# A change to a kernel

A Trainium2 kernel in Tile for eight cores. Each change is traced through the code before it is run; then its result is given, and at the end why.

## The inputs

From the reference program:

~~~python
kernel_name = 'mk_prb_d1_jaxref_r8_894094'
~~~

The reference program's inputs, by name, type and shape, before any split over the cores:

~~~text
L0_attn_x: bfloat16 [16, 512, 128]
L0_attn_Wq: bfloat16 [16, 64, 128]
L0_attn_bq: bfloat16 [16, 64]
L0_attn_Wk: bfloat16 [16, 64, 128]
L0_attn_bk: bfloat16 [16, 64]
L0_attn_Wv: bfloat16 [16, 64, 128]
L0_attn_bv: bfloat16 [16, 64]
L0_attn_proj: bfloat16 [1024, 128]
L0_ffn_W: bfloat16 [128, 128]
L0_ffn_Wp: bfloat16 [32, 128]
L0_ffn_bp: bfloat16 [32]
L0_ffn_sim: bfloat16 [32, 4]
L0_ffn_temp: bfloat16 [1]
L0_ffn_Wd0: bfloat16 [1, 128]
L0_ffn_Wu0: bfloat16 [128, 1]
L0_ffn_Wd1: bfloat16 [2, 128]
L0_ffn_Wu1: bfloat16 [128, 2]
L0_ffn_Wd2: bfloat16 [4, 128]
L0_ffn_Wu2: bfloat16 [128, 4]
L0_ffn_Wd3: bfloat16 [8, 128]
L0_ffn_Wu3: bfloat16 [128, 8]
~~~

## The kernel

This version passes the check below.

~~~python
import itertools
from contextlib import ExitStack
import concourse.bass as bass
import concourse.tile as tile
from concourse import mybir
from concourse.libnrt import (
    PhysicalAddress,
    get_dma_mask_from_physical,
    logical_to_physical_core_id,
)
from concourse.masks import make_identity
F32 = mybir.dt.float32
BF16 = mybir.dt.bfloat16
ACT = mybir.ActivationFunctionType
ALU = mybir.AluOpType
AX = mybir.AxisListType
NB = 2
S = 512
E = 128
H = 16
NP = 8
NG = 4
NJ = 4
CLAMP_MAX = 4.605170185988092
OFF = [0, 512, 896, 1152]
LEN = [512, 384, 256, 128]
def input_shard_spec():
    return {"L0_attn_x": (("core_a", "core_b", "hbm"), None, None)}
def kernel(tc: tile.TileContext, ins: dict, outs: list) -> None:
    nc = tc.nc
    out = outs[0]
    with ExitStack() as es:
        pool = lambda name, bufs: es.enter_context(tc.sbuf_pool(name=name, bufs=bufs))
        psum = lambda name, bufs: es.enter_context(tc.psum_pool(name=name, bufs=bufs))
        Kernel(
            tc, nc, ins, out, pool("const", 1), pool("work", 2), pool("ptp", 3),
            psum("ps_sc", 2), psum("ps_m", 4),
        ).run()
class Kernel:
    def __init__(self, tc, nc, ins, out, const, work, ptp, ps_sc, ps_m):
        self.tc, self.nc, self.ins, self.out = tc, nc, ins, out
        self.const, self.work, self.ptp = const, work, ptp
        self.ps_sc, self.ps_m = ps_sc, ps_m
    def ct(self, shape, dt, name):
        return self.const.tile(shape, dt, name=name)
    def ms(self, shape, dt, name):
        return self.ps_m.tile(shape, dt, name=name, tag="m")
    def evac(self, out, in_, eng, bias=None):
        nc = self.nc
        if eng == "s":
            if bias is None:
                nc.scalar.copy(out=out, in_=in_)
            else:
                nc.scalar.activation(out=out, in_=in_, func=ACT.Identity, bias=bias)
        elif bias is None:
            nc.vector.tensor_copy(out=out, in_=in_)
        else:
            nc.vector.tensor_scalar(out=out, in0=in_, scalar1=bias, scalar2=None, op0=ALU.add)
    def load(self):
        nc, ins, ct = self.nc, self.ins, self.ct
        self.own = [ct([128, 2, E], BF16, f"own{i}") for i in range(NG)]
        self.recv = [ct([128, 7, 2 * E], BF16, f"recv{i}") for i in range(NG)]
        self.x = ct([128, NB, NJ, E], BF16, "x")
        self.wq = ct([128, NP, E], BF16, "wq")
        self.wk = ct([128, NP, E], BF16, "wk")
        self.wv = ct([128, NP, E], BF16, "wv")
        self.pj = ct([128, 16, E], BF16, "pj")
        self.wo = ct([128, E], BF16, "wo")
        self.bqv = ct([32, 2, 64], BF16, "bqv")
        self.wpd = ct([47, E], BF16, "wpd")
        self.usb = ct([128, NJ, 32], BF16, "usb")
        self.sim = ct([32, 4], BF16, "sim")
        self.bp = ct([32, 1], BF16, "bp")
        self.sim_b = ct([128, 4, 32], BF16, "sim_b")
        self.tmp_c = ct([128, 1], BF16, "tmp_c")
        wrr = lambda n: ins[n][:, :, :].flatten().rearrange("(i p e) -> p i e", p=128, e=E)
        def load_x(b):
            nc.sync.dma_start(
                out=self.x[:, b], in_=ins["L0_attn_x"][b].rearrange("(j p) e -> p j e", p=128)
            )
        def halves(eng, dst, n, g):
            eng.dma_start(out=dst[:, 4 * g : 4 * g + 4], in_=wrr(n)[:, 4 * g : 4 * g + 4])
        load_x(0)
        halves(nc.scalar, self.wq, "L0_attn_Wq", 0)
        halves(nc.sync, self.wk, "L0_attn_Wk", 0)
        for r, n in ((0, "L0_attn_bq"), (16, "L0_attn_bv")):
            nc.scalar.dma_start(
                out=self.bqv[r : r + 16], in_=ins[n][:, :].unsqueeze(1).to_broadcast([H, 2, 64])
            )
        self.eps = ct([128, 1], F32, "eps")
        nc.vector.memset(self.eps[:], 1e-5)
        self.zero = ct([128, 512], BF16, "zero")
        nc.vector.memset(self.zero[:], 0.0)
        self.rec = ct([128, NB * NP, 2, NJ], F32, "rec")
        self.mhalf = ct([128, 12], F32, "mhalf")
        nc.vector.memset(self.mhalf[:], -0.5)
        self.warm = ct([128, 1], F32, "warm")
        nc.scalar.activation(out=self.warm[:], in_=self.eps[:], func=ACT.Sqrt)
        self.ident = ct([128, 128], BF16, "ident")
        make_identity(nc, self.ident[:])
        nc.gpsimd.memset(self.usb[:], 0.0)
        halves(nc.sync, self.wv, "L0_attn_Wv", 0)
        load_x(1)
        halves(nc.sync, self.wq, "L0_attn_Wq", 1)
        halves(nc.sync, self.wk, "L0_attn_Wk", 1)
        nc.sync.dma_start(out=self.wpd[0:32, :], in_=ins["L0_ffn_Wp"][:, :])
        nc.sync.dma_start(
            out=self.sim_b[:].rearrange("p k r -> p (k r)"),
            in_=ins["L0_ffn_sim"][:, :].flatten().partition_broadcast(128),
        )
        nc.sync.dma_start(out=self.sim[:], in_=ins["L0_ffn_sim"][:, :])
        nc.sync.dma_start(out=self.bp[:], in_=ins["L0_ffn_bp"][:].unsqueeze(1))
        nc.sync.dma_start(out=self.tmp_c[:], in_=ins["L0_ffn_temp"][:].partition_broadcast(128))
        halves(nc.sync, self.wv, "L0_attn_Wv", 1)
        r0 = 0
        for i, r in enumerate((1, 2, 4, 8)):
            nc.sync.dma_start(
                out=self.wpd[32 + r0 : 32 + r0 + r, :], in_=ins[f"L0_ffn_Wd{i}"][:, :]
            )
            nc.gpsimd.dma_start(
                out=self.usb[:, 0, r0 : r0 + r], in_=ins[f"L0_ffn_Wu{i}"][:, :]
            )
            r0 += r
        for two in range(2):
            nc.sync.dma_start(
                out=self.pj[64 * two : 64 * two + 64],
                in_=ins["L0_attn_proj"][:, :].rearrange("(m d) e -> d m e", d=64),
            )
        nc.sync.dma_start(out=self.wo[:], in_=ins["L0_ffn_W"][:, :])
    def constants(self):
        nc, ct = self.nc, self.ct
        self.perm = ct([128, 128], BF16, "perm")
        nc.gpsimd.tensor_copy(
            out=self.perm[:].rearrange("p (m i) -> p m i", i=8),
            in_=self.ident[:].rearrange("p (i m) -> p m i", m=16),
        )
        self.V = ct([128, NB, NJ, H, 65], BF16, "V")
        for b in range(NB):
            nc.gpsimd.memset(self.V[:, b, :, :, 64:65], 8.0)
        self.st = ct([128, NB * NJ, 6], F32, "st")
        self.mv = ct([128, NB * NJ, 2], F32, "mv")
        self.rstd = ct([128, NB * NJ], F32, "rstd")
        self.xn = ct([128, NB, NJ, E], BF16, "xn")
        self.xnT = ct([128, NB, S], BF16, "xnT")
        self.xT = ct([128, NB, S], BF16, "xT")
        self.wqT = ct([128, NP * 128], BF16, "wqT")
        self.wkT = ct([128, NP * 128], BF16, "wkT")
        self.wvT = ct([128, NP * 128], BF16, "wvT")
        self.bq_f = ct([128, NP], F32, "bq_f")
        self.woT = ct([128, E], BF16, "woT")
        self.mT = ct([128, 47], BF16, "mT")
        self.QT = ct([128, NB, NP, S], BF16, "QT")
        self.KT = ct([128, NB, NP, S], BF16, "KT")
    def ln(self, b, eng):
        nc, st, mv, rstd = self.nc, self.st, self.mv, self.rstd
        ks = slice(b * NJ, (b + 1) * NJ)
        for j in range(NJ):
            nc.vector.bn_stats(out=st[:, b * NJ + j, :], in_=self.x[:, b, j, :])
            if b and j == 1:
                yield
        yield
        for j in range(NJ):
            nc.vector.bn_aggr(out=mv[:, b * NJ + j, :], in_=st[:, b * NJ + j, :])
        if b == 0:
            sd = self.work.tile([128, NJ], F32, name="sd")
            nc.scalar.activation(out=sd[:], in_=mv[:, ks, 1], func=ACT.Sqrt, bias=self.eps[:])
            nc.vector.reciprocal(out=rstd[:, ks], in_=sd[:])
            nc.scalar.activation(out=self.warm[:], in_=self.eps[:], func=ACT.Exp)
        else:
            ve = self.work.tile([128, NJ], F32, name="ve")
            nc.vector.tensor_scalar(
                out=ve[:], in0=mv[:, ks, 1], scalar1=1e-5, scalar2=None, op0=ALU.add
            )
            nc.gpsimd.tensor_tensor(
                out=rstd[:, ks], in0=ve[:], in1=self.mhalf[:, 0:NJ], op=ALU.pow
            )
            yield
            yield
        for j in range(NJ):
            k = b * NJ + j
            eng.tensor_scalar(
                out=self.xn[:, b, j, :], in0=self.x[:, b, j, :], scalar1=mv[:, k, 0:1],
                scalar2=rstd[:, k : k + 1], op0=ALU.subtract, op1=ALU.mult,
            )
            if b and j == 1:
                yield
        if b:
            yield
            self.xtrans(self.xn, self.xnT, 1, "v")
    def xtrans(self, src, dst, b, eng):
        t = self.ms([128, S], BF16, "xt")
        for j in range(NJ):
            self.nc.tensor.transpose(t[:, j * 128 : (j + 1) * 128], src[:, b, j, :], self.ident[:])
        self.evac(dst[:, b, :], t[:], eng)
    def biases(self):
        nc = self.nc
        t = self.ms([128, 32], BF16, "bt")
        nc.tensor.transpose(
            t[:], self.bqv[:].rearrange("h two d -> h (two d)"), self.ident[0:32, 0:32]
        )
        self.bT = self.ct([128, 32], BF16, "bT")
        nc.vector.tensor_copy(out=self.bT[:], in_=t[:])
        for two in range(2):
            hs = slice(64 * two, 64 * two + 64)
            nc.vector.tensor_copy(
                out=self.bq_f[hs, :].rearrange("p (g q) -> p g q", g=2),
                in_=self.bT[hs, 0:16].rearrange("p (g r) -> p g r", g=2)[:, :, 4 * two : 4 * two + 4],
            )
    def wtrans(self, w, wT, g, eng, paired=True):
        t = self.ms([128, 512], BF16, "wt")
        for i in range(4):
            self.nc.tensor.transpose(
                t[:, i * 128 : (i + 1) * 128], w[:, 4 * g + i, :], self.ident[:]
            )
        dst = wT[:, g * 512 : (g + 1) * 512]
        if paired:
            self.evac(
                dst.rearrange("e (q two d) -> e two q d", two=2, q=4),
                t[:].rearrange("e (two q d) -> e two q d", two=2, q=4), eng,
            )
        else:
            self.evac(dst, t[:], eng)
    def qproj(self, b, p, eng):
        t = self.ms([128, 512], F32, "qp")
        self.nc.tensor.matmul(
            t[:], lhsT=self.wqT[:, p * 128 : (p + 1) * 128], rhs=self.xnT[:, b, :], start=True,
            stop=True,
        )
        self.evac(self.QT[:, b, p, :], t[:], eng, bias=self.bq_f[:, p : p + 1])
    def kproj(self, b, p, eng):
        t = self.ms([128, 512], F32, "kp")
        self.nc.tensor.matmul(
            t[:], lhsT=self.wkT[:, p * 128 : (p + 1) * 128], rhs=self.xnT[:, b, :], start=True,
            stop=True,
        )
        self.evac(self.KT[:, b, p, :], t[:], eng)
    def vproj(self, b, j, g, eng):
        t = self.ms([128, 512], F32, "vp")
        self.nc.tensor.matmul(
            t[:], lhsT=self.xnT[:, b, j * 128 : (j + 1) * 128],
            rhs=self.wvT[:, g * 512 : (g + 1) * 512], start=True, stop=True,
        )
        self.evac(
            self.V[:, b, j, g * 8 : (g + 1) * 8, 0:64], t[:].rearrange("p (h d) -> p h d", d=64),
            eng,
        )
    def small(self):
        nc, ct = self.nc, self.ct
        t = self.ms([128, 128], BF16, "wot")
        nc.tensor.transpose(t[:], self.wo[:], self.ident[:])
        self.evac(self.woT[:], t[:], "v")
        for j in range(1, NJ):
            nc.gpsimd.tensor_copy(out=self.usb[:, j, :], in_=self.usb[:, 0, :])
        yield
        self.ubig = ct([128, NJ, E], BF16, "ubig")
        nc.gpsimd.memset(self.ubig[:], 0.0)
        yield
        ut = self.ms([128, 128], BF16, "ut")
        nc.tensor.transpose(ut[:], self.usb[:].rearrange("p j r -> p (j r)"), self.ident[:])
        yield
        for j in range(NJ):
            self.evac(self.ubig[32 * j : 32 * j + 32, j, :], ut[32 * j : 32 * j + 32, :], "v")
        self.bvx = ct([128, NP, 32], BF16, "bvx")
        for two in range(2):
            hs = slice(64 * two, 64 * two + 64)
            for g in range(2):
                h0 = 16 + 8 * g + 4 * two
                nc.gpsimd.tensor_copy(
                    out=self.bvx[hs, 4 * g : 4 * g + 4, :],
                    in_=self.bT[hs, h0 : h0 + 4].unsqueeze(2).to_broadcast([64, 4, 32]),
                )
            yield
        cb = self.ms([128, E], F32, "cb")
        for m in range(16):
            nc.tensor.matmul(
                cb[:], lhsT=self.ident[:], rhs=self.pj[:, m, :], start=(m == 0), stop=(m == 15)
            )
            if m % 4 == 3:
                yield
        self.pjs = ct([128, E], BF16, "pjs")
        nc.vector.tensor_scalar(
            out=self.pjs[:], in0=cb[:], scalar1=0.125, scalar2=None, op0=ALU.mult
        )
    def score(self, c):
        nc = self.nc
        k, i = divmod(c, 3)
        b, p = divmod(k, NP)
        ts = ((0,), (1,), (2, 3))[i]
        if i == 0:
            self.pt[k] = self.ptp.tile([128, 2, 1408], BF16, name="pt")
        pt = self.pt[k]
        sc = self.ps_sc.tile([128, 2, 512], F32, name="sc", tag="sc")
        n = sum(LEN[t] for t in ts)
        o = 0
        for t in ts:
            for h in range(2):
                nc.tensor.matmul(
                    sc[:, h, o : o + LEN[t]],
                    lhsT=self.KT[64 * h : 64 * h + 64, b, p, t * 128 : (t + 1) * 128],
                    rhs=self.QT[64 * h : 64 * h + 64, b, p, t * 128 : 512],
                    start=(o == 0), stop=True, skip_group_check=True,
                )
            o += LEN[t]
        nc.scalar.activation(
            out=pt[:, :, OFF[ts[0]] : OFF[ts[0]] + n], in_=sc[:, :, 0:n], func=ACT.Exp,
            scale=0.125,
        )
        if i < 2:
            d = pt[:, :, OFF[i] : OFF[i] + 128]
            pattern = [[0, 2], [1, 128]]
        else:
            d = pt[:, :, OFF[2] : OFF[2] + 512].rearrange("p h (a c) -> p h a c", a=2)
            d = d[:, :, :, 0:128]
            pattern = [[0, 2], [0, 2], [1, 128]]
        nc.gpsimd.affine_select(
            out=d, in_=d, pattern=pattern, compare_op=ALU.is_ge, fill=0.0, base=0,
            channel_multiplier=-1,
        )
    def attend(self, k):
        nc = self.nc
        b, p = divmod(k, NP)
        pt = self.pt.pop(k)
        zs = self.zs[k] = self.work.tile([128, NJ, 2, 64], BF16, name="zs")
        for h in range(2):
            z = self.ms([128, 260], F32, "z")
            for j in range(NJ):
                for t in range(j + 1):
                    c = OFF[t] + (j - t) * 128
                    nc.tensor.matmul(
                        z[:, 65 * j : 65 * j + 65], lhsT=pt[:, h, c : c + 128],
                        rhs=self.V[:, b, t, 8 * (p // 4) + 4 * h + p % 4, :],
                        start=(j == 0 and t == 0), stop=(t == j), skip_group_check=True,
                    )
            zv = z[:].rearrange("p (j c) -> p j c", c=65)
            rec = self.rec[:, k, h, :]
            nc.vector.reciprocal(out=rec, in_=zv[:, :, 64])
            nc.vector.tensor_tensor(
                out=zs[:, :, h, :], in0=zv[:, :, 0:64],
                in1=rec.unsqueeze(2).to_broadcast([128, NJ, 64]), op=ALU.mult,
            )
    def turn(self, k):
        nc = self.nc
        zs = self.zs.pop(k)
        p = k % NP
        if p % 4 == 0:
            self.ztS[k // 4] = self.work.tile([128, 16, 4, 32], BF16, name="ztS")
        ztS = self.ztS[k // 4]
        zt = self.ms([128, S], BF16, "zt")
        for j in range(NJ):
            nc.tensor.transpose(
                zt[:, j * 128 : (j + 1) * 128], zs[:, j].rearrange("p h d -> p (h d)"),
                self.perm[:],
            )
        nc.vector.tensor_copy(
            out=ztS[:, :, p % 4, :].rearrange("p m (j i) -> p j m i", i=8),
            in_=zt[:].rearrange("p (j m i) -> p j m i", m=16, i=8),
        )
    def project_base(self, i):
        nc = self.nc
        b, g = divmod(i, 2)
        ops = self.ops[i] = [self.ms([128, E], F32, "op") for _ in range(2)]
        for two in range(2):
            j = 2 * g + two
            nc.tensor.matmul(
                ops[two][:], lhsT=self.xnT[:, b, j * 128 : (j + 1) * 128], rhs=self.woT[:],
                start=True, stop=False,
            )
            nc.tensor.matmul(
                ops[two][:], lhsT=self.gT[:, b, :], rhs=self.ubig[:, j, :], start=False,
                stop=False,
            )
    def project(self, i, part):
        nc = self.nc
        b, g = divmod(i, 2)
        ops, ztS = self.ops[i], self.ztS[i]
        hs = [slice(0, 64), slice(64, 128)]
        if part == 0:
            for two in range(2):
                nc.tensor.matmul(
                    ops[two][:],
                    lhsT=self.bvx[hs[two], 4 * g : 4 * g + 4, :].rearrange("p q i -> p (q i)"),
                    rhs=self.pjs[hs[two], :], start=False, stop=False,
                )
        for m in range(8 * part, 8 * part + 8):
            for two in range(2):
                nc.tensor.matmul(
                    ops[two][:],
                    lhsT=ztS[hs[two], m].rearrange("p q i -> p (q i)"),
                    rhs=self.pj[hs[two], m, :], start=False, stop=(m == 15),
                )
        if part == 1:
            for two in range(2):
                nc.vector.tensor_tensor(
                    out=self.own[i][:, two, :], in0=ops[two][:],
                    in1=self.x[:, b, 2 * g + two, :], op=ALU.add,
                )
    def run(self):
        tc, nc = self.tc, self.nc
        self.pt, self.zs, self.ztS, self.ops = {}, {}, {}, {}
        self.load()
        self.constants()
        engines = {
            mybir.EngineType.PE, mybir.EngineType.Activation, mybir.EngineType.DVE,
            mybir.EngineType.Pool,
        }
        with tc.collective(
            replica_groups=[list(range(8))], shared_outs=[r[:] for r in self.recv], sems=NG
        ) as cc:
            with tc.manual_schedule(engines=engines):
                self.prologue()
                self.loop(cc)
    def prologue(self):
        nc = self.nc
        for _ in range(9):
            t = self.ps_sc.tile([128, 2, 512], F32, name="sc", tag="sc")
            nc.tensor.matmul(
                t[:, 0, :], lhsT=self.zero[:, 0:128], rhs=self.zero[:], start=True, stop=True
            )
        for _ in self.ln(0, nc.vector):
            pass
        self.wtrans(self.wq, self.wqT, 0, "s")
        self.wtrans(self.wk, self.wkT, 0, "s")
        self.xtrans(self.xn, self.xnT, 0, "v")
        self.biases()
        self.kproj(0, 0, "s")
        self.qproj(0, 0, "v")
    def loop(self, cc):
        tc, nc = self.tc, self.nc
        n_units = NB * NP
        steps = 3 * n_units // 2
        fill = {n: [] for n in range(-1, steps + 8)}
        late = {n: [] for n in range(-1, steps + 8)}
        def q(n, k, eng):
            fill[n].append(lambda: self.qproj(*divmod(k, NP), eng))
        def kk(n, k, eng):
            fill[n].append(lambda: self.kproj(*divmod(k, NP), eng))
        def v(n, b, j, g, eng):
            fill[n].append(lambda: self.vproj(b, j, g, eng))
        def at(n, f, *a):
            fill[n].append(lambda: f(*a))
        kk(0, 1, "s"), q(0, 1, "v")
        at(0, self.wtrans, self.wv, self.wvT, 0, "v", False)
        v(1, 0, 0, 0, "s"), v(1, 0, 1, 0, "v")
        v(1, 0, 2, 0, "s"), v(1, 0, 3, 0, "v")
        kk(2, 2, "s"), q(2, 2, "v")
        kk(3, 3, "s"), q(3, 3, "v")
        at(4, self.wtrans, self.wk, self.wkT, 1, "v")
        at(4, self.wtrans, self.wq, self.wqT, 1, "v")
        kk(5, 4, "s"), q(5, 4, "v")
        at(5, self.wtrans, self.wv, self.wvT, 1, "v", False)
        kk(6, 5, "s"), q(6, 5, "v")
        v(6, 0, 0, 1, "s"), v(7, 0, 1, 1, "v")
        v(7, 0, 2, 1, "s"), v(7, 0, 3, 1, "v")
        for k in range(6, n_units):
            n = (3 * k) // 2 - 1
            kk(n, k, "s"), q(n, k, "v")
        for j in range(NJ):
            v(10 + j, 1, j, 0, "sv"[j % 2])
            v(16 + j, 1, j, 1, "sv"[j % 2])
        chain = itertools.chain
        back = [
            chain(self.ln(1, nc.vector), self.small()),
            chain(self.router_w(), self.router_x(0), self.router_x(1), self.router_g()),
        ]
        def pump():
            for t in list(back):
                if next(t, self) is self:
                    back.remove(t)
        def step(now):
            n = now
            if n < steps:
                self.score(2 * n)
                self.score(2 * n + 1)
            for f in late[n]:
                f()
            if n >= 1:
                pump()
            for i, f in enumerate(fill[n]):
                f()
                if n >= 1:
                    pump()
            for k in range(n_units):
                if (3 * k + 2) // 2 + 2 == n:
                    self.turn(k)
                    if k % 4 == 3:
                        n = max(n, 11)
                        at(n + 1, self.project_base, k // 4)
                        late[n + 2].append(lambda i=k // 4: self.project(i, 0))
                        late[n + 3].append(lambda i=k // 4: self.project(i, 1))
                        late[n + 3].append(
                            lambda i=k // 4: exchange(
                                tc, nc, cc, i, self.own, self.recv, self.out
                            )
                        )
            n = now
            for k in range(n_units):
                if (3 * k + 2) // 2 + 1 == n:
                    self.attend(k)
            if n >= 1:
                pump()
        for n in range(steps + 6):
            step(n)
    def router_w(self):
        nc, ct = self.nc, self.ct
        t = self.ms([128, 47], BF16, "mt")
        nc.tensor.transpose(t[:], self.wpd[:], self.ident[0:47, 0:47])
        self.evac(self.mT[:], t[:], "v")
        ws = ct([128, 4], F32, "ws")
        self.bpx = bpx = ct([32, 128], BF16, "bpx")
        nc.vector.tensor_copy(out=bpx[:], in_=self.bp[:].to_broadcast([32, 128]))
        ones = ct([128, 128], BF16, "ones")
        nc.vector.memset(ones[:], 1.0 / E)
        yield
        t = self.ms([128, 8], F32, "wsp")
        nc.tensor.matmul(
            t[:, 0:4], lhsT=self.wpd[0:32, :], rhs=self.sim[:], start=True, stop=True,
            skip_group_check=True,
        )
        nc.tensor.matmul(
            t[:, 4:8], lhsT=bpx[:], rhs=self.sim[:], start=False, stop=True,
            skip_group_check=True,
        )
        self.bs = ct([128, 4], F32, "bs")
        nc.vector.tensor_copy(out=ws[:], in_=t[:, 0:4])
        nc.vector.tensor_copy(out=self.bs[:], in_=t[:, 4:8])
        yield
        def split(src, name):
            parts = ct([128, 3, 4], BF16, name)
            res = src
            for i in range(3):
                nc.vector.tensor_copy(out=parts[:, i], in_=res[:])
                if i < 2:
                    nxt = ct([128, 4], F32, f"{name}{i}")
                    nc.vector.tensor_tensor(
                        out=nxt[:], in0=res[:], in1=parts[:, i], op=ALU.subtract
                    )
                    res = nxt
            return parts
        w3 = split(ws, "w3")
        yield
        yield
        t = self.ms([128, 4], F32, "wmp")
        for i in range(3):
            nc.tensor.matmul(t[:], lhsT=ones[:], rhs=w3[:, i], start=(i == 0), stop=(i == 2))
        wc = ct([128, 4], F32, "wc")
        nc.vector.tensor_tensor(out=wc[:], in0=ws[:], in1=t[:], op=ALU.subtract)
        yield
        self.wc3 = split(wc, "c3")
        yield
        simr = self.sim_b[:].rearrange("p k r -> p (k r)").rearrange("p (r k) -> p k r", k=4)
        s2 = ct([128, 4, 32], F32, "s2")
        nc.vector.tensor_tensor(out=s2[:], in0=simr, in1=simr, op=ALU.mult)
        self.n2 = ct([128, 12], F32, "n2")
        nc.vector.tensor_reduce(out=self.n2[:, 8:12], in_=s2[:], axis=AX.X, op=ALU.add)
        self.tsc = ct([128, 1], F32, "tsc")
        nc.vector.tensor_scalar(
            out=self.tsc[:], in0=self.tmp_c[:], scalar1=CLAMP_MAX, scalar2=None, op0=ALU.min
        )
        yield
        nc.scalar.activation(out=self.tsc[:], in_=self.tsc[:], func=ACT.Exp)
        yield
    def router_x(self, b):
        nc, ct = self.nc, self.ct
        if b == 0:
            self.num = ct([128, NB * NJ, 4], F32, "num")
            self.dn = ct([128, NB * NJ, 15], F32, "dn")
        ks = slice(b * NJ, (b + 1) * NJ)
        self.xtrans(self.x, self.xT, b, "v")
        yield
        yield
        t = self.ms([128, NJ, 51], F32, "lp")
        for j in range(NJ):
            tok = slice(j * 128, (j + 1) * 128)
            nc.tensor.matmul(
                t[:, j, 0:47], lhsT=self.xnT[:, b, tok], rhs=self.mT[:], start=(j == 0),
                stop=False, skip_group_check=True,
            )
            nc.tensor.matmul(
                t[:, j, 0:32], lhsT=self.bpx[:], rhs=self.ident[0:32, 0:32], start=False,
                stop=True, skip_group_check=True,
            )
            for i in range(3):
                nc.tensor.matmul(
                    t[:, j, 47:51], lhsT=self.xT[:, b, tok], rhs=self.wc3[:, i], start=False,
                    stop=(i == 2), skip_group_check=True,
                )
            if j == 1:
                yield
        yield
        sq = ct([128, NJ, 32], F32, f"sq{b}")
        nc.scalar.activation(out=sq[:], in_=t[:, :, 0:32], func=ACT.Square)
        nc.vector.tensor_copy(out=self.dn[:, ks], in_=t[:, :, 32:47])
        nc.vector.tensor_tensor(
            out=self.num[:, ks], in0=t[:, :, 47:51],
            in1=self.rstd[:, ks].unsqueeze(2).to_broadcast([128, NJ, 4]), op=ALU.mult,
        )
        yield
        nc.vector.tensor_reduce(out=self.n2[:, ks], in_=sq[:], axis=AX.X, op=ALU.add)
    def router_g(self):
        nc, ct, K8 = self.nc, self.ct, NB * NJ
        nc.vector.tensor_scalar(
            out=self.n2[:], in0=self.n2[:], scalar1=1e-24, scalar2=None, op0=ALU.max
        )
        yield
        rn = ct([128, 12], F32, "rn")
        for i in range(3):
            r = slice(4 * i, 4 * i + 4)
            nc.gpsimd.tensor_tensor(
                out=rn[:, r], in0=self.n2[:, r], in1=self.mhalf[:, r], op=ALU.pow
            )
            yield
        yield
        sn = ct([128, 4], F32, "sn")
        nc.vector.tensor_scalar(
            out=sn[:], in0=rn[:, 8:12], scalar1=self.tsc[:], scalar2=None, op0=ALU.mult
        )
        l2 = ct([128, K8, 4], F32, "l2")
        vtt = lambda o, a, c, op: nc.vector.tensor_tensor(out=o, in0=a, in1=c, op=op)
        wide = lambda a: a.unsqueeze(2).to_broadcast([128, K8, 4])
        row = lambda a: a.unsqueeze(1).to_broadcast([128, K8, 4])
        vtt(l2[:], self.num[:], row(self.bs[:]), ALU.add)
        vtt(l2[:], l2[:], row(sn[:]), ALU.mult)
        yield
        vtt(l2[:], l2[:], wide(rn[:, 0:8]), ALU.mult)
        mx = ct([128, K8], F32, "mx")
        nc.vector.tensor_reduce(out=mx[:], in_=l2[:], axis=AX.X, op=ALU.max)
        l3 = ct([128, K8, 4], F32, "l3")
        vtt(l3[:], l2[:], wide(mx[:]), ALU.subtract)
        yield
        le = ct([128, K8, 4], F32, "le")
        nc.scalar.activation(out=le[:], in_=l3[:], func=ACT.Exp)
        eq = ct([128, K8, 4], F32, "eq")
        nc.vector.tensor_scalar(
            out=eq[:], in0=l3[:], scalar1=0.0, scalar2=None, op0=ALU.is_ge
        )
        yield
        cm = ct([128, K8, 4], F32, "cm")
        nc.vector.memset(cm[:, :, 0:1], 0.0)
        nc.vector.tensor_copy(out=cm[:, :, 1:2], in_=eq[:, :, 0:1])
        vtt(cm[:, :, 2:3], eq[:, :, 0:1], eq[:, :, 1:2], ALU.max)
        vtt(cm[:, :, 3:4], cm[:, :, 2:3], eq[:, :, 2:3], ALU.max)
        gt = ct([128, K8, 4], F32, "gt")
        vtt(gt[:], eq[:], cm[:], ALU.is_gt)
        se = ct([128, K8], F32, "se")
        nc.vector.tensor_reduce(out=se[:], in_=le[:], axis=AX.X, op=ALU.add)
        gv = ct([128, K8], F32, "gv")
        nc.vector.reciprocal(out=gv[:], in_=se[:])
        vtt(gt[:], gt[:], wide(gv[:]), ALU.mult)
        yield
        gd = ct([128, K8, 32], BF16, "gd")
        nc.vector.memset(gd[:], 0.0)
        r0 = 0
        for i, r in enumerate((1, 2, 4, 8)):
            vtt(
                gd[:, :, r0 : r0 + r], self.dn[:, :, r0 : r0 + r],
                gt[:, :, i : i + 1].to_broadcast([128, K8, r]), ALU.mult,
            )
            r0 += r
        yield
        yield
        self.gT = ct([128, NB, 128], BF16, "gT")
        t = self.ms([128, NB, 128], BF16, "gtp")
        for b in range(NB):
            nc.tensor.transpose(
                t[:, b, :], gd[:, b * NJ : (b + 1) * NJ].rearrange("p j r -> p (j r)"),
                self.ident[:],
            )
        nc.vector.tensor_copy(out=self.gT[:], in_=t[:])
def exchange(tc, nc, cc, i, owns, recvs, out):
    own, recv, sem = owns[i], recvs[i], cc.sems[i]
    b, g = divmod(i, 2)
    for arm in tc.SwitchCoreId([mybir.EngineType.Pool, mybir.EngineType.SP], n=128):
        rank = arm.logical % 8
        base = arm.logical - rank
        phys = lambda r: logical_to_physical_core_id(base + r, arm.node_id_4, trn_type="TRN2")
        dst = phys(0)
        if rank:
            pa = PhysicalAddress.from_phys(dst, node_id=arm.node_id_4)
            cc.remote_dma(
                recv[:, rank - 1, :], own[:].rearrange("p j e -> p (j e)"), remote_sem=sem,
                pid=pa.pnc, routing_id=pa.rid,
                dma_engine_mask=get_dma_mask_from_physical(arm.pa.phys, dst),
            )
        else:
            cc.wait_entry_barrier(synchronizes=[recv[:]])
            ov = out.rearrange("(r b) (g j p) e -> b g p r j e", b=NB, g=2, p=128)
            nc.sync.dma_start(out=ov[b, g, :, 0], in_=own[:])
            n = sum(get_dma_mask_from_physical(phys(r), dst).bit_count() for r in range(1, 8))
            cc.wait_inc(sem, n, acquire=[recv[:]])
            for j in range(2):
                nc.sync.dma_start(
                    out=ov[b, g, :, 1:8, j], in_=recv[:, :, j * E : (j + 1) * E]
                )
~~~

## The check

Each version is built for the chip and then run in the instruction-level simulator with its race detector on. The run must end, and the outputs must be finite and agree with the reference within bounds. A version can fail by a data race, a semaphore race, a deadlock, NaN or inf, wrong values, a read of memory that it has not written, or a refusal by the build. The simulator fills memory that was never written with NaN and refuses most reads of bytes that still belong to an earlier tile. Tile gives a tile its slot at its first write; tiles of one tag take their slots in the order in which the code first writes them, while other ready work may be reordered; a deadlock over slots is found when the kernel is built.

## Change 1, to the kernel above

~~~diff
--- before.py
+++ after.py
@@ -424,12 +424,15 @@
         self.biases()
         self.kproj(0, 0, "s")
         self.qproj(0, 0, "v")
+        self.wtrans(self.wv, self.wvT, 0, "s", False)
     def loop(self, cc):
         tc, nc = self.tc, self.nc
         n_units = NB * NP
         steps = 3 * n_units // 2
-        fill = {n: [] for n in range(-1, steps + 8)}
-        late = {n: [] for n in range(-1, steps + 8)}
+        before = {n: [] for n in range(steps + 8)}
+        fill = {n: [] for n in range(steps + 8)}
+        base = {n: [] for n in range(steps + 8)}
+        proj = {n: [] for n in range(steps + 8)}
         def q(n, k, eng):
             fill[n].append(lambda: self.qproj(*divmod(k, NP), eng))
         def kk(n, k, eng):
@@ -438,25 +441,18 @@
             fill[n].append(lambda: self.vproj(b, j, g, eng))
         def at(n, f, *a):
             fill[n].append(lambda: f(*a))
-        kk(0, 1, "s"), q(0, 1, "v")
-        at(0, self.wtrans, self.wv, self.wvT, 0, "v", False)
-        v(1, 0, 0, 0, "s"), v(1, 0, 1, 0, "v")
-        v(1, 0, 2, 0, "s"), v(1, 0, 3, 0, "v")
-        kk(2, 2, "s"), q(2, 2, "v")
-        kk(3, 3, "s"), q(3, 3, "v")
-        at(4, self.wtrans, self.wk, self.wkT, 1, "v")
-        at(4, self.wtrans, self.wq, self.wqT, 1, "v")
-        kk(5, 4, "s"), q(5, 4, "v")
-        at(5, self.wtrans, self.wv, self.wvT, 1, "v", False)
-        kk(6, 5, "s"), q(6, 5, "v")
-        v(6, 0, 0, 1, "s"), v(7, 0, 1, 1, "v")
-        v(7, 0, 2, 1, "s"), v(7, 0, 3, 1, "v")
-        for k in range(6, n_units):
-            n = (3 * k) // 2 - 1
-            kk(n, k, "s"), q(n, k, "v")
-        for j in range(NJ):
-            v(10 + j, 1, j, 0, "sv"[j % 2])
-            v(16 + j, 1, j, 1, "sv"[j % 2])
+        for k in range(1, n_units):
+            n = 3 * (k // 2) - (1 if k % 2 else 2)
+            n = max(n, 0)
+            q(n, k, "v"), kk(n, k, "s")
+        v(0, 0, 0, 0, "s"), v(0, 0, 1, 0, "v")
+        v(1, 0, 2, 0, "v"), v(1, 0, 3, 0, "s")
+        v(3, 0, 0, 1, "s"), v(4, 0, 1, 1, "v"), v(6, 0, 2, 1, "s"), v(7, 0, 3, 1, "v")
+        v(9, 1, 0, 0, "s"), v(10, 1, 1, 0, "v"), v(12, 1, 2, 0, "s"), v(13, 1, 3, 0, "v")
+        v(15, 1, 0, 1, "s"), v(16, 1, 1, 1, "v"), v(18, 1, 2, 1, "s"), v(19, 1, 3, 1, "v")
+        at(2, self.wtrans, self.wv, self.wvT, 1, "v", False)
+        at(3, self.wtrans, self.wk, self.wkT, 1, "v")
+        at(3, self.wtrans, self.wq, self.wqT, 1, "v")
         chain = itertools.chain
         back = [
             chain(self.ln(1, nc.vector), self.small()),
@@ -466,40 +462,38 @@
             for t in list(back):
                 if next(t, self) is self:
                     back.remove(t)
-        def step(now):
-            n = now
+        def send(i):
+            exchange(tc, nc, cc, i, self.own, self.recv, self.out)
+        for n in range(steps + 6):
+            u, r = divmod(n, 3)
             if n < steps:
                 self.score(2 * n)
                 self.score(2 * n + 1)
-            for f in late[n]:
+            for i in proj[n]:
+                self.project(i, 0)
+                self.project(i, 1)
+                send(i)
+            if n:
+                pump()
+            for f in fill[n]:
                 f()
-            if n >= 1:
+            if n:
                 pump()
-            for i, f in enumerate(fill[n]):
-                f()
-                if n >= 1:
-                    pump()
-            for k in range(n_units):
-                if (3 * k + 2) // 2 + 2 == n:
-                    self.turn(k)
-                    if k % 4 == 3:
-                        n = max(n, 11)
-                        at(n + 1, self.project_base, k // 4)
-                        late[n + 2].append(lambda i=k // 4: self.project(i, 0))
-                        late[n + 3].append(lambda i=k // 4: self.project(i, 1))
-                        late[n + 3].append(
-                            lambda i=k // 4: exchange(
-                                tc, nc, cc, i, self.own, self.recv, self.out
-                            )
-                        )
-            n = now
-            for k in range(n_units):
-                if (3 * k + 2) // 2 + 1 == n:
-                    self.attend(k)
-            if n >= 1:
+            k = 2 * (u - 1) + 1 if r == 0 else 2 * u if r == 2 else -1
+            if 0 <= k < n_units:
+                self.attend(k)
+            k = 2 * (u - 1) + r
+            if r < 2 and 0 <= k < n_units:
+                self.turn(k)
+                if k % 4 == 3:
+                    m = n + 3 if n + 3 < steps else n + 1
+                    m = max(m, 13)
+                    base[m - 1].append(k // 4)
+                    proj[m].append(k // 4)
+            if n:
                 pump()
-        for n in range(steps + 6):
-            step(n)
+            for i in base[n]:
+                self.project_base(i)
     def router_w(self):
         nc, ct = self.nc, self.ct
         t = self.ms([128, 47], BF16, "mt")
~~~

### Trace

1. The hunks in order.
 - `prologue`: adds `self.wtrans(self.wv, self.wvT, 0, "s", False)`, which takes one "m" PSUM tile, a ScalarE evacuation, and `wvT[:, 0:512]`.
 - `loop` tables: `late` goes; `before` (never used), `base` and `proj` come, with keys 0..31.
 - Fill list: new step numbers for `qproj`, `kproj`, `vproj` and the g=1 `wtrans` calls (QT, KT, V, wqT, wkT, wvT, tag "m").
 - Step body: `attend` and `turn` keep their steps and swap order within the step, while `project_base`, `project` and `exchange` are placed anew; `pump` runs three times a step instead of two plus one per fill entry. This touches pt (3 slots), zs (2), ztS (2), ops (two "m" tiles) and the four collective semaphores.

2. Prologue line. `wtrans` with `paired=False` writes a [128,512] BF16 PSUM tile by transposes of `wv[:, 0..3]`, loaded by `halves(nc.sync, self.wv, "L0_attn_Wv", 0)`. `self.evac(dst, t[:], eng)` is a ScalarE copy from PSUM to SBUF, and ScalarE has access to both. The old call in `fill[0]` is removed, so `wvT` g=0 has one writer, ahead of every `vproj`. Closed.

3. Are Q and K written before `score` reads them? Pair k first scores at chunk 3k, step floor(3k/2), ahead of that step's fill. The new step is `3 * (k // 2) - (1 if k % 2 else 2)`, floored at 0.
 - k=0: prologue. k=1: written at 0, read at 1. k=2: 1, then 3. k=3: 2, then 4.
 - k=8: 10, then 12. k=14: 19, then 21. k=15: 20, then 22.
 - In general, even k=2a is written at 3a-2 and read at 3a; odd k is written at 3a-1 and read at 3a+1. Every write comes first.

4. Are the second weight halves in time? k=4 projects at 4 and k=5 at 5; `wkT` and `wqT` g=1 are made in `fill[3]`. `fill[2]` makes `wvT` g=1, and the first g=1 value projection is `v(3, 0, 0, 1, "s")`. Closed.

5. V. `attend` runs even k=2a at 3a+2 and odd k=2a+1 at 3a+3 (n=2: k=0; n=3: k=1; n=24: k=15). Values for b=0 g=0 are written at steps 0 and 1, needed at 2; b=0 g=1 at 3, 4, 6, 7, needed by k=4 at 8; b=1 g=0 at 9, 10, 12, 13, needed by k=8 at 14; b=1 g=1 at 15, 16, 18, 19, needed by k=12 at 20. All sixteen (b, j, g) triples appear once. V's column 64 comes from the untouched memset.

6. Are the scores complete before `attend`? The last chunk 3k+2 falls in step 3a+1 for k=2a and 3a+2 for k=2a+1, each one step before its attend. For pt's three slots, k=3 first writes at step 4 and pt[0] is freed at 2; k=4 writes at 6 and pt[1] is freed at 3. The spacing repeats, so no score waits on a later attend.

7. zs and ztS. `turn` runs k=2a at 3a+3, k=2a+1 at 3a+4. At step 3 attend(1) takes the second zs, then turn(0) frees the first; turn(1) is at 4, attend(2) at 5. At most two are live. The last is turn(15) at n=25, inside `range(steps + 6)`, which ends at 29. ztS[0] opens at 3, ztS[1] at 9, ztS[2] at 15, ztS[3] at 21. The slots that ztS[2] and ztS[3] need were last read by `project` at 13 and 16 (step 8). Closed.

8. Base and project steps. k=3 turns at 7: m=10, raised to 13, so base 12 and project 13. k=7 turns at 13: base 15, project 16. k=11 turns at 19: m=22, base 21, project 22. k=15 turns at 25: 28 is not below 24, so m=26, base 25, project 26. `base[25]` is appended in step 25 before `for i in base[n]` at that step's end, so it is seen. All four sends occur.

9. Do `gT`, `ubig`, `woT`, `bvx` and `pjs` exist by then, now that pumping is slower? Pumps start at n=1, three a step.
 - Router chain: 8 yields in `router_w`, 5 in each `router_x`, 11 in `router_g`, 29 in all. `gT` is written in the 30th call, the last pump of step 10. Base 0 comes after the 36th. Closed with six spare.
 - Other chain: `ln(1)` yields 6 times, so `xnT[1]` and `woT` come in call 7 (step 3). `small` yields 9 times; `ubig` is filled at call 10, `bvx` by 11, `pjs` at call 16 (step 6).
 - Between the chains, `router_x(1)` starts at call 14 and reads `xnT[1]` at call 16, after call 7; its `rstd` for b=1 is written at call 3. Fill step 9 is the first reader of `xnT[1]` among the projections, later than step 3.

10. "m" slots: four tiles of one bank each, beside `ps_sc` with 2 × 2 banks, 8 banks in all. Tiles that stay open across pumps: `ut` (calls 9 to 10), `cb` (12 to 16), `lp` (11 to 13 and 16 to 18). At most two are open together, which leaves two for fills, z and zt, and each of those is evacuated by the call that makes it. Could `ops` block? Both ops are taken at the end of step m-1, and step m does only `score` (tag "sc") before `project(i, 0)` and `project(i, 1)` finish them. No "m" tile is first written in between. Calls 30 and later hold nothing open, so two slots remain at step 12. No cycle appears.

11. PSUM accumulation. Each op tile has its own bank and its `start=True` is in `project_base`; only `score` matmuls to other banks follow before accumulation resumes. The Trainium skill's PSUM page says that `first_mm` clears bits in the bank written, so those scores leave the open sums alone. The two row halves in `project` write `ops[0]` and `ops[1]`, different banks, so the page's warning about row tiles sharing a bank is not met.

12. `exchange`. The order of i is still 0, 1, 2, 3 (steps 13, 16, 22, 26), each with its own `cc.sems[i]`, `own[i]` and `recv[i]`. `send(i)` follows `project(i, 1)`, which writes both halves of `own[i]`. In `exchange` ranks 1 to 7 send data to rank 0 and rank 0 sends none back, so an earlier placement likely makes no circle between cores. The increment count and the wait are unchanged. The internals of `wait_inc` and of the entry barrier are not printed.

13. Python details. The closures `q`, `kk`, `v`, `at` take their own parameters, so the loop's `n`, `k`, `r` do not leak into them. `before` is never read. `send(i)` is called at once. No removed name is used later.

14. Weighing. No read before its write, no slot held past need, no changed semaphore count. The riskiest new access is `project_base(0)` reading `self.gT` with fewer pumps; `m = max(m, 13)` closes it, since base 12 follows pump 36 and `gT` needs 30. Next is slot pressure on "m", closed by placing base at the end of the step before `project`. The forecast is that the version passes.

Verdict before the run: it passes the check (chance of passing: 91 in 100).

### Result

The version passed the check.

## Why change 1 passed

A near version read memory that it had not written, or went out of bounds:

~~~text
concourse.bass_interp.WorkerFailure: Worker process crashed during simulation: 1 (exit code 1), 2 (exit code 1), 3 (exit code 1), 4 (exit code 1), 5 (exit code 1), 6 (exit code 1), 7 (exit code 1), 8 (exit code 1)
Worker 1 raised RuntimeError: Attempt to read data for sbuf tensor wvT_184 (id: 43) accessed memory that's uninitialized
(The other workers' errors are in this exception's `raised`, and on stderr.)
~~~

From that version to this one:

~~~diff
--- before.py
+++ after.py
@@ -425,4 +425,5 @@
         self.kproj(0, 0, "s")
         self.qproj(0, 0, "v")
+        self.wtrans(self.wv, self.wvT, 0, "s", False)
     def loop(self, cc):
         tc, nc = self.tc, self.nc
@@ -441,4 +442,8 @@
         def at(n, f, *a):
             fill[n].append(lambda: f(*a))
+        for k in range(1, n_units):
+            n = 3 * (k // 2) - (1 if k % 2 else 2)
+            n = max(n, 0)
+            q(n, k, "v"), kk(n, k, "s")
         v(0, 0, 0, 0, "s"), v(0, 0, 1, 0, "v")
         v(1, 0, 2, 0, "v"), v(1, 0, 3, 0, "s")
@@ -446,8 +451,4 @@
         v(9, 1, 0, 0, "s"), v(10, 1, 1, 0, "v"), v(12, 1, 2, 0, "s"), v(13, 1, 3, 0, "v")
         v(15, 1, 0, 1, "s"), v(16, 1, 1, 1, "v"), v(18, 1, 2, 1, "s"), v(19, 1, 3, 1, "v")
-        for k in range(1, n_units):
-            n = 3 * (k // 2) - (1 if k % 2 else 2)
-            n = max(n, 0)
-            q(n, k, "v"), kk(n, k, "s")
         at(2, self.wtrans, self.wv, self.wvT, 1, "v", False)
         at(3, self.wtrans, self.wk, self.wkT, 1, "v")
@@ -475,22 +476,19 @@
             if n:
                 pump()
-            k = 2 * (u - 1) + r
-            if r < 2 and k >= 0:
-                if k < n_units:
-                    self.turn(k)
-                    if k % 4 == 3:
-                        m = n + 3 if n + 3 < steps else n + 1
-                        m = max(m, 13)
-                        base[m - 1].append(k // 4)
-                        proj[m].append(k // 4)
+            for f in fill[n]:
+                f()
             if n:
                 pump()
-            for f in fill[n]:
-                f()
-                if n:
-                    pump()
             k = 2 * (u - 1) + 1 if r == 0 else 2 * u if r == 2 else -1
             if 0 <= k < n_units:
                 self.attend(k)
+            k = 2 * (u - 1) + r
+            if r < 2 and 0 <= k < n_units:
+                self.turn(k)
+                if k % 4 == 3:
+                    m = n + 3 if n + 3 < steps else n + 1
+                    m = max(m, 13)
+                    base[m - 1].append(k // 4)
+                    proj[m].append(k // 4)
             if n:
                 pump()
~~~

The place most likely to break is the first read of `wvT`. `v(0, 0, 0, 0, "s")` and `v(0, 0, 1, 0, "v")` now sit in `fill[0]`, and `vproj` reads `rhs=self.wvT[:, g * 512 : (g + 1) * 512]`, here columns 0 to 511. Change 1 deletes `at(0, self.wtrans, self.wv, self.wvT, 0, "v", False)`, which wrote those columns in the kernel before it. What takes its place is the prologue line `self.wtrans(self.wv, self.wvT, 0, "s", False)`, whose evacuation is issued before `loop` begins, so Tile sees a write ahead of every read.

The near version lacks that line. Its only other `wvT` writer is `at(2, self.wtrans, self.wv, self.wvT, 1, "v", False)`, which fills columns 512 to 1023. The message names `wvT_184` and uninitialized memory; the reader is likely the first g=0 `vproj` matmul, since the message gives no instruction. The deciding rule comes from the check and the message: a plain matmul's read of SBUF that was never written is refused.

The passing version's g=1 half is safe too: written in step 2, first read by `v(3, 0, 0, 1, "s")`. The other thin margin, `gT`, holds: it is written in pump call 30, and base 0 follows call 36.

The trace in hindsight. The forecast was right. Step 2 decided it: it noticed the old `fill[0]` call was removed and named the prologue line as the one writer of `wvT` g=0 ahead of every `vproj`, which is exactly what the near version lacks. Step 14 ranked `gT` as the riskier access instead; its count of 30 calls against 36 recounts correctly. Step 12 left the collective internals unprinted; the settled fact that `cc.wait_inc` only declares a count, which later accesses of `recv` wait for, closes that doubt for `wait_inc`; the entry barrier's internals stay unprinted, and only the pass speaks for them. The pass also settles the slot count of step 10 for the build. Chip behaviour was not run.

To carry over. When a change moves a producer out of a per-step work list, find, for each half of the buffer, the write that now precedes its earliest reader in program order; here each `wvT` half has its own `wtrans` call.
